# A change to a kernel

A Trainium2 kernel in raw Bass. Each change is traced through the code before it is run; then its result is given, and at the end why.

## The inputs

From the reference program:

~~~python
kernel_name = 'mk_seq_preln_d1_jaxref_r4_a0181b'
_drawn_inputs = setup_inputs
def setup_inputs(seed: int=0):
    np.random.seed(seed)
    _w = jnp.asarray
    def _L0_attn_setup():
        import jax, jax.numpy as jnp
        import numpy as np
        import math
        D_MODEL = 256
        NUM_HEADS = 16
        D_K = D_MODEL // NUM_HEADS
        THETA = 10000.0
        MAX_SEQ_LEN = 512
        B, S = (2, 512)
        def _trunc_normal(key, shape, std):
            x = jax.random.normal(key, shape, dtype=jnp.float32) * std
            return jnp.clip(x, -3.0 * std, 3.0 * std)
        def _rope(x):
            seq_len, d_k = (x.shape[-2], x.shape[-1])
            freqs = 1.0 / THETA ** (jnp.arange(0, d_k, 2, dtype=jnp.float32) / d_k)
            angles = jnp.arange(seq_len, dtype=jnp.float32)[:, None] * freqs[None, :]
            cos, sin = (jnp.cos(angles), jnp.sin(angles))
            x_even, x_odd = (x[..., 0::2], x[..., 1::2])
            x_even_rot = x_even * cos - x_odd * sin
            x_odd_rot = x_even * sin + x_odd * cos
            out = jnp.stack([x_even_rot, x_odd_rot], axis=-1)
            return out.reshape(x.shape)
        key = jax.random.key(seed)
        kx, kq, kk, kv, ko = jax.random.split(key, 5)
        std = math.sqrt(2.0 / (D_MODEL + D_MODEL))
        return {'x': jax.random.normal(kx, (B, S, D_MODEL), dtype=jnp.float32), 'Wq': _trunc_normal(kq, (D_MODEL, D_MODEL), std), 'Wk': _trunc_normal(kk, (D_MODEL, D_MODEL), std), 'Wv': _trunc_normal(kv, (D_MODEL, D_MODEL), std), 'Wo': _trunc_normal(ko, (D_MODEL, D_MODEL), std)}
    _L0_attn_in = _L0_attn_setup()
    def _L0_ffn_setup():
        import jax, jax.numpy as jnp
        import numpy as np
        B, S, D = (4, 512, 256)
        N_EXPERTS, EXPERT_SIZE = (16, 64)
        WIDTH = N_EXPERTS * EXPERT_SIZE
        key = jax.random.key(seed)
        k_x, k_w1, k_w2, k_g = jax.random.split(key, 4)
        x = jax.random.normal(k_x, (B, S, D), dtype=jnp.float32)
        w1 = jax.random.normal(k_w1, (D, WIDTH), dtype=jnp.float32) / np.sqrt(D).astype(np.float32)
        b1 = jnp.zeros((WIDTH,), dtype=jnp.float32)
        w2 = jax.random.normal(k_w2, (WIDTH, D), dtype=jnp.float32) / np.sqrt(WIDTH).astype(np.float32)
        b2 = jnp.zeros((D,), dtype=jnp.float32)
        return {'x': x, 'w1': w1, 'b1': b1, 'w2': w2, 'b2': b2}
    _L0_ffn_in = _L0_ffn_setup()
    _d = {'L0_attn_x': _L0_attn_in['x'], 'L0_attn_Wq': _L0_attn_in['Wq'], 'L0_attn_Wk': _L0_attn_in['Wk'], 'L0_attn_Wv': _L0_attn_in['Wv'], 'L0_attn_Wo': _L0_attn_in['Wo'], 'L0_ffn_w1': _L0_ffn_in['w1'], 'L0_ffn_b1': _L0_ffn_in['b1'], 'L0_ffn_w2': _L0_ffn_in['w2'], 'L0_ffn_b2': _L0_ffn_in['b2']}
    _x0 = _d['L0_attn_x']
    _d['L0_attn_x'] = jax.random.normal(jax.random.fold_in(jax.random.key(seed), 1), (4, 2048, 256), dtype=_x0.dtype)
    del _x0
    return _d
def setup_inputs(seed=0):
    import zlib
    import numpy as np
    out = dict(_drawn_inputs(seed))
    spreads = {'L0_ffn_b1': (0.0, 0.1), 'L0_ffn_b2': (0.0, 0.1)}
    factors = {}
    for name, (base, spread) in spreads.items():
        noise = np.random.default_rng([zlib.crc32(name.encode()), seed]).standard_normal(out[name].shape)
        drawn = base * np.exp(spread * noise) if base else spread * noise
        out[name] = jnp.asarray(drawn.astype(out[name].dtype))
    for name, factor in factors.items():
        out[name] = (out[name] * factor).astype(out[name].dtype)
    return out
~~~

## The kernel

This version passes the check below. Parts that the changes do not touch are left out, as marked.

~~~python
from contextlib import ExitStack
import numpy as np
import concourse.bass as bass
from concourse import mybir
ALU = mybir.AluOpType
ACT = mybir.ActivationFunctionType
AX = mybir.AxisListType
F32 = mybir.dt.float32
F16 = mybir.dt.float16
P = 128
B, S, D, H, F = 4, 2048, 256, 16, 1024
DK = D // H
CH = 512
NC = S // CH
TPC = CH // P
NCHUNK = B * NC
KD = D // P
KF = F // P
G = 4
NG = H // G
GC = G * DK
NIT = B * NG
EPS = 1e-5
SX = 64.0
SH = 16.0
SQK = SX * SX
ROLE_ROWS = 3 * DK
MAXROW = ROLE_ROWS
HROWS = 64
MROWS = 32
NP = G // 2
STEPS = [(c, kb) for c in range(NC) for kb in range(TPC * (c + 1))]
NS = len(STEPS)
CHUNK_END = [max(s for s in range(NS) if STEPS[s][0] == c) for c in range(NC)]
CHUNK_START = [min(s for s in range(NS) if STEPS[s][0] == c) for c in range(NC)]
HALF_STEP = CHUNK_END[NC // 2 - 1] + 1
PAIRS = NP * NS
NDIAG = NC * TPC
MASKED = -1e30
def is_diagonal(s):
    c, kb = STEPS[s]
    return kb >= TPC * c
def diagonals(s):
    return sum(is_diagonal(t) for t in range(s))
def terms(a_hi, a_lo, b_hi, b_lo):
    return ((a_hi, b_hi), (a_hi, b_lo), (a_lo, b_hi))
def load_m(sp, ops, qk_d, i, p):
    for j in range(G):
        rows = slice(MROWS * j, MROWS * j + DK)
        for qk, dst in ((0, ops.mq[rows, p]), (1, ops.mk[rows, p])):
            src = qk_d[bass.ds(i, 1), 0, qk, DK * j:DK * (j + 1), :].rearrange("a r t -> (a r) t")
            sp.dma_start(dst, src).then_inc(ops.m_in[p], 16)
def load_a(sp, ops, qk_d, i, p):
    for qk, roles in ((0, (0, 1, 0)), (1, (0, 0, 1))):
        for r, hl in enumerate(roles):
            for jj in range(2):
                rows = slice(HROWS * jj + DK * r, HROWS * jj + DK * (r + 1))
                dst = (ops.ak if qk else ops.aq)[rows, p]
                src = qk_d[bass.ds(i, 1), hl, qk].rearrange("a (jp jj r) t -> (a jj) r jp t", jj=2, r=DK)
                sp.dma_start(dst, src[jj]).then_inc(ops.a_in[p], 16)
def load_x(sp, ops, x, n, p):
    sp.dma_start(ops.xin[:, p], x[bass.ds(n * CH, CH), :].rearrange("(t p) d -> p t d", p=P)).then_inc(ops.x_in[p], 16)
def load_att(sp, ops, att_d, b, cc, p):
    for dst, hl in ((ops.att_hi, 0), (ops.att_lo, 1)):
        for g in range(NG):
            src = att_d[hl, bass.ds(NG * b + g, 1), :, cc * CH:(cc + 1) * CH].rearrange(
                "a (j r) t -> (a j) r t", r=2 * DK)[:, 0:DK, :]
            sp.dma_start(dst[GC * (g % 2):GC * (g % 2 + 1), p, g // 2, :], src).then_inc(ops.att_in[p], 16)
class Operands:
    def __init__(self, nc, ctx):
        self.mq = ctx.enter_context(nc.sbuf_tensor("mq", [P, 2, S], F16))
        self.mk = ctx.enter_context(nc.sbuf_tensor("mk", [P, 2, S], F16))
        self.aq = ctx.enter_context(nc.sbuf_tensor("aq", [P, 2, NP, S], F16))
        self.ak = ctx.enter_context(nc.sbuf_tensor("ak", [P, 2, NP, S], F16))
        self.ident = ctx.enter_context(nc.sbuf_tensor("ident_sb", [P, P], F32))
        self.mask = ctx.enter_context(nc.sbuf_tensor("mask_sb", [P, CH], F32))
        self.const_in = ctx.enter_context(nc.semaphore("const_in"))
        self.xin = ctx.enter_context(nc.sbuf_tensor("xin3", [P, 2, TPC, D], F32))
        self.att_hi = ctx.enter_context(nc.sbuf_tensor("att_hi", [P, 2, KD, CH], F16))
        self.att_lo = ctx.enter_context(nc.sbuf_tensor("att_lo", [P, 2, KD, CH], F16))
        self.x_in = [ctx.enter_context(nc.semaphore(f"x_in{p}")) for p in range(2)]
        self.att_in = [ctx.enter_context(nc.semaphore(f"att_in{p}")) for p in range(2)]
        self.m_in = [ctx.enter_context(nc.semaphore(f"m_in{p}")) for p in range(2)]
        self.a_in = [ctx.enter_context(nc.semaphore(f"a_in{p}")) for p in range(2)]
def stage1(nc, x, w_qkv, cos_d, sin_d, ident_d, mask_d, qk_d, v_d, ops):
    with ExitStack() as ctx:
        def sb(name, shape, dt):
            return ctx.enter_context(nc.sbuf_tensor(name, shape, dt))
        def sem(name):
            return ctx.enter_context(nc.semaphore(name))
        NW = 3 * D
# ... lines 92 to 111 left out
        ps = ctx.enter_context(nc.psum_tensor("s1_ps", [P, 8, CH], F32))
        XT_BANK, QK_BANK, V_BANK = 0, 2, 6
# ... lines 114 to 128 left out
        MANY = NC + 1
# ... lines 130 to 138 left out
        def _(sp):
            def load_x(n, p):
                sp.dma_start(xin[:, p], x[bass.ds(n * CH, CH), :].rearrange("(t p) d -> p t d", p=P)
                             ).then_inc(x_in[p], 16)
            for g in range(NG):
                sp.sem_inc(qk_out[g], 32)
            for pair in range(2):
                sp.sem_inc(v_out[pair], 16)
            load_x(0, 0)
            sp.dma_start(ops.ident[:], ident_d).then_inc(ident_in, 16)
            sp.dma_start(w_f[:], w_qkv.rearrange("(k p) n -> p k n", p=P)).then_inc(w_in, 16)
            load_x(1, 1)
            for dst, src in ((cos, cos_d), (sin, sin_d)):
                sp.dma_start(dst[:], src).then_inc(trig_in, 16)
            sp.dma_start(ops.mask[:], mask_d).then_inc(ops.const_in, 16)
            for n in range(2):
                sp.wait_ge(xn_done, n + 1)
                load_x(n + 2, n)
            def step(n, cc, b, first, left):
                for g in range(NG):
                    sp.wait_ge(rlo_done, NG * (n + 1) + g + 1)
                    for hl, src in ((1, r_lo), (0, r_hi)):
                        dst = qk_d[bass.ds(NG * b + g, 1), hl, :, :, cc * CH:(cc + 1) * CH].rearrange(
                            "a q r t -> (a q r) t")
                        sp.dma_start(dst, src[:, g, :]).then_inc(qk_out[g], 16)
                    if g == 1 and left > 4:
                        sp.wait_ge(xn_done, n + 3)
                        load_x(n + 4, cc % 2)
                for pair in range(2):
                    sp.wait_ge(v_copied, 2 * (n + 1) + pair + 1)
                    dst = v_d[:, TPC * cc + 2 * pair:TPC * cc + 2 * pair + 2, bass.ds(NG * b, NG), :].rearrange(
                        "p t g n -> p t (g n)")
                    sp.dma_start(dst, vst[:, pair].rearrange("p t h e -> p t (h e)")).then_inc(v_out[pair], 16)
                if left == NC:
                    sp.wait_ge(ops_preset, 4)
                    for i in range(2):
                        sp.wait_ge(qk_out[i], 32 * (NC + 1))
                        load_m(sp, ops, qk_d, i, i)
                if left == NC - 1:
                    load_a(sp, ops, qk_d, 0, 0)
            steps(step, sp)
            for g in range(NG):
                sp.wait_ge(qk_out[g], 32 * (NCHUNK + 1))
            for pair in range(2):
                sp.wait_ge(v_out[pair], 16 * (NCHUNK + 1))
        @block.tensor
        def _(pe):
            def transposes(n, p):
                pe.wait_ge(xn_done, n + 1)
                if not isinstance(n, int) or n > 0:
                    pe.wait_ge(xlo_done, n)
                for k in range(KD):
                    for t in range(TPC):
                        last = nc.tensor.transpose(ps[:, XT_BANK + k, t * P:(t + 1) * P],
                                                   xn[:, p, t, k * P:(k + 1) * P], ops.ident[:])
                last.then_inc(xt_ready, 1)
            def project_qk(n, p, g):
                pe.wait_ge(rot_read, NG * n + g + 1)
                mm = [(w, xt, k) for w, xt in terms(w_hi, w_lo, xt_hi, xt_lo) for k in range(KD)]
                for q, (w, xt, k) in enumerate(mm):
                    last = nc.tensor.matmul(ps[:, QK_BANK + g], w[:, k, 2 * GC * g:2 * GC * (g + 1)], xt[:, p, k],
                                            start=q == 0, stop=q == len(mm) - 1)
                last.then_inc(qk_ready, 1)
            def project_v(n, p):
                for pair in range(2):
                    pe.wait_ge(v_copied, 2 * n + pair + 1)
                    for t in range(2):
                        mm = [(xt, w, k) for xt, w in terms(xt_hi, xt_lo, w_hi, w_lo) for k in range(KD)]
                        for q, (xt, w, k) in enumerate(mm):
                            tt = 2 * pair + t
                            last = nc.tensor.matmul(ps[:, V_BANK + pair, t * D:(t + 1) * D],
                                                    xt[:, p, k, tt * P:(tt + 1) * P], w[:, k, 2 * D:3 * D],
                                                    start=q == 0, stop=q == len(mm) - 1)
                    last.then_inc(v_ready, 1)
            def step(n, cc, b, first, left):
                p = cc % 2
                pe.wait_ge(xlo_done, n + 1)
                project_qk(n, p, 0)
                project_qk(n, p, 1)
                if left > 1:
                    transposes(n + 1, 1 - p)
                project_qk(n, p, 2)
                project_qk(n, p, 3)
                project_v(n, p)
            pe.wait_ge(ident_in, 16)
            transposes(0, 0)
            pe.wait_ge(w_done, 1)
            steps(step, pe)
# ... lines 227 to 240 left out
            def invert_std(n, p):
                dve.wait_ge(std_done, n + 1)
                nc.vector.reciprocal(rstd[:, p, :], std[:, p, :]).then_inc(rstd_done, 1)
# ... lines 244 to 255 left out
            def split_rot(n, g):
                dve.wait_ge(rhi_done, NG * n + g + 1)
                nc.vector.tensor_tensor(r_lo[:, g], rot_a[:, g], r_hi[:, g], ALU.subtract).then_inc(rlo_done, 1)
# ... lines 259 to 297 left out
        def _(pool):
            nc.gpsimd.memset(vst[:], 1.0 / SX).then_inc(v_preset, 1)
            for buffer in (ops.mq, ops.mk, ops.aq):
                nc.gpsimd.memset(buffer[:].bitcast(F32), 0.0).then_inc(ops_preset, 1)
            pool.wait_ge(trig_in, 32)
            with pool.Fori(0, B) as b:
                for cc in range(NC):
                    for g in range(NG):
                        u = NG * (NC * b + cc) + g
                        tok = slice(cc * CH, (cc + 1) * CH)
                        pool.wait_ge(rot_read, u + 1 + NG)
                        nc.gpsimd.tensor_tensor(rot_b[:, g], rot_b[:, g], sin[:, tok], ALU.mult).then_inc(rotsin_done, 1)
                        pool.wait_ge(rotsin_done, u + 1)
                        nc.gpsimd.tensor_tensor(rot_a[:, g], rot_a[:, g], rot_b[:, g], ALU.add).then_inc(rot_done, 1)
        @block.scalar
        def _(act):
# ... lines 314 to 363 left out
            for n in range(2):
# ... lines 365 to 367 left out
                if n == 0:
                    act.wait_ge(w_in, 16)
                    nc.scalar.activation(w_hi[:], w_f[:], ACT.Copy, scale=SX).then_inc(whi_done, 1)
                    hi_xt(0, 0)
            act.wait_ge(v_preset, 1)
# ... lines 373 to 377 left out
def stage2(nc, x, qk_d, v_d, att_d, weight_ds, weights, ops):
    with ExitStack() as ctx:
        def sb(name, shape, dt):
            return ctx.enter_context(nc.sbuf_tensor(name, shape, dt))
        def sem(name):
            return ctx.enter_context(nc.semaphore(name))
        ident, mask = ops.ident, ops.mask
        mq, mk, aq, ak, m_in, a_in = ops.mq, ops.mk, ops.aq, ops.ak, ops.m_in, ops.a_in
        v = sb("s2_v", [P, 2, S // P, G, 2 * DK], F32)
        part = sb("s2_part", [P, 2, G, 8, NC], F32)
        qmax = sb("s2_qmax", [P, 2, G * 8], F32)
        nrow = sb("s2_nrow", [G * 8, 2, P], F16)
# ... lines 390 to 396 left out
        y_lo = sb("s2_y_lo", [P, 2, CH], F16)
        w_f = [sb(f"s2_w{q}_f", hi.shape, F32) for q, (hi, lo) in enumerate(weights)]
        ps = ctx.enter_context(nc.psum_tensor("s2_ps", [P, 8, CH], F32))
        M_BANK, NM, S_BANK, SB, O_BANK = 0, 2, 4, 3, 7
        A_DMAS = 2 * 3 * 2
        part_preset = sem("s2_part_preset")
        v_in = [sem(f"s2_v_in{p}") for p in range(2)]
        m_ready, m_read = sem("s2_m_ready"), sem("s2_m_read")
# ... lines 405 to 410 left out
        ot_done, rsum_done, yt_done = sem("s2_ot_done"), sem("s2_rsum_done"), sem("s2_yt_done")
        y_done, yhi_done, ylo_done = sem("s2_y_done"), sem("s2_yhi_done"), sem("s2_ylo_done")
        y_out = [sem(f"s2_y_out{p}") for p in range(2)]
        M_BEFORE, M_ITER = PAIRS + 1, PAIRS + 2
        ROWS2_STEP, ROWS1_STEP = CHUNK_START[1] + 1, HALF_STEP + 1
        TURN_STEP = [CHUNK_START[2] + 2, CHUNK_START[2] + 5, CHUNK_START[3] + 3, CHUNK_START[1] + 1]
        BACK, SPLIT = 2, 4
        LATE = NC - 1
        ST = G * NS
        def m_use(i, s, pair):
            return M_BEFORE + i * M_ITER + NP * s + pair + (s > ROWS2_STEP) + (s > ROWS1_STEP)
        def rows_use(i, half):
            s = (ROWS1_STEP, ROWS2_STEP)[half]
            return M_BEFORE + i * M_ITER + NP * (s + 1) + (half == 0)
        assert 2 * M_ITER % NM == 0
        def bank_of(p, local):
            return M_BANK + 2 * ((M_BEFORE + p * M_ITER + local) % NM)
        def m_bank(p, s, pair):
            return bank_of(p, NP * s + pair + (s > ROWS2_STEP) + (s > ROWS1_STEP))
        def rows_bank(p, half):
            s = (ROWS1_STEP, ROWS2_STEP)[half]
            return bank_of(p, NP * (s + 1) + (half == 0))
        def second_rows_use(i, last):
            return M_BEFORE + i * M_ITER if last else rows_use(i, 1)
        def second_rows_bank(p, last):
            return bank_of(p, 0) if last else rows_bank(p, 1)
        def s_bank(s, j):
            return S_BANK + (G * s + j) % SB
        def read_before(i, s, j):
            u = G * s + j
            last_in_bank = u - SB if u >= SB else max(t for t in range(ST) if t % SB == u) - ST
            return ST * i + last_in_bank + 1
        def qtile(s):
            c, kb = STEPS[s]
            if is_diagonal(s):
                return TPC * (c + 1) - 1 - (kb - TPC * c), c
            return TPC * c + kb // c, kb % c
        block = ctx.enter_context(nc.Block())
        @block.sync
        def _(sp):
            def load_v(i, p):
                sp.dma_start(v[:, p].rearrange("p k j e -> p k (j e)"),
                             v_d[:, :, bass.ds(i, 1), :].rearrange("p k a n -> p k (a n)")).then_inc(v_in[p], 16)
            def rows(i, p, half, use):
                sp.wait_ge(m_read, NM + use + 1)
                for j in range(G):
                    row = HROWS * (j % 2) + MAXROW
                    sp.dma_start(aq[row:row + 1, p, j // 2, half * S // 2:(half + 1) * S // 2],
                                 nrow[8 * j:8 * j + 8, half, :]).then_inc(rows_in[half], 16)
            def store(i, c):
                sp.wait_ge(ylo_done, NC * i + c + 1 + 2)
                for hl, src in ((1, y_lo), (0, y_hi)):
                    dst = att_d[hl, bass.ds(i, 1), :, c * CH:(c + 1) * CH].rearrange("a p t -> (a p) t")
                    sp.dma_start(dst, src[:, c % 2]).then_inc(y_out[c % 2], 16)
            def iteration(i, p, first=False, last=False, load2=True):
                if load2:
                    sp.wait_ge(m_ready, M_BEFORE + i * M_ITER)
                    load_m(sp, ops, qk_d, i + 2, p)
                rows(i, p, 1, second_rows_use(i, last))
                if not first:
                    store(i - 1, NC - 1)
                if not last:
                    if not first:
                        sp.wait_ge(pv_done, NS * i + 2)
                    load_a(sp, ops, qk_d, i + 1, 1 - p)
                    load_v(i + 1, 1 - p)
                store(i, 0)
                if not last:
                    rows(i + 1, 1 - p, 0, rows_use(i, 0))
                if last:
                    for q in range(2):
                        sp.wait_ge(y_out[q], 32 * NG * NC // 2)
                    for n in range(2):
                        load_x(sp, ops, x, n, n)
                        load_att(sp, ops, att_d, 0, n, n)
                store(i, 1)
                store(i, 2)
            load_v(0, 0)
            for dst, src in zip(w_f, weight_ds):
                sp.dma_start(dst[:], src.rearrange("(k p) n -> p k n", p=P)).then_inc(w_in, 16)
            rows(0, 0, 0, M_BEFORE - 1)
            iteration(0, 0, first=True)
            for i in range(1, NIT - 3, 2):
                iteration(i, 1)
                iteration(i + 1, 0)
            iteration(NIT - 3, 1)
            iteration(NIT - 2, 0, load2=False)
            iteration(NIT - 1, 1, last=True, load2=False)
            store(NIT - 1, NC - 1)
            for p in range(2):
                sp.wait_ge(y_out[p], 16 * 2 * NIT * NC // 2)
        @block.tensor
        def _(pe):
            def max_pair(p, s, pair, use, bank):
                qt, kc = qtile(s)
                w = min(CH, (qt + 1) * P - kc * CH)
                pe.wait_ge(m_read, use + 1)
                for jj in range(2):
                    row = MROWS * (2 * pair + jj)
                    last = nc.tensor.matmul(ps[:, bank + jj, 0:w], mq[row:row + MROWS, p, qt * P:(qt + 1) * P],
                                            mk[row:row + MROWS, p, kc * CH:kc * CH + w], start=True, stop=True)
                last.then_inc(m_ready, 1)
            def max_rows(half, use, bank, qmax_count):
                pe.wait_ge(qmax_done, qmax_count)
                pe.wait_ge(m_read, use + 1)
                nc.tensor.transpose(ps[0:G * 8, bank, 0:P], qmax[:, half, :], ident[:]).then_inc(m_ready, 1)
            def score_tile(i, p, s, j):
                c, kb = STEPS[s]
                q0 = max(0, kb - TPC * c) * P
                pe.wait_ge(p_done, G + read_before(i, s, j))
                rows = slice(HROWS * (j % 2), HROWS * (j % 2 + 1))
                nc.tensor.matmul(ps[:, s_bank(s, j), q0:CH], ak[rows, p, j // 2, kb * P:(kb + 1) * P],
                                 aq[rows, p, j // 2, c * CH + q0:(c + 1) * CH], start=True, stop=True
                                 ).then_inc(s_ready, 1)
            def pv_step(i, p, s):
                c, kb = STEPS[s]
                q0 = max(0, kb - TPC * c) * P
                if kb == 0:
                    pe.wait_ge(o_copied, NC * i + c)
                if is_diagonal(s):
                    pe.wait_ge(mask_done, G * (NDIAG * i + diagonals(s) + 1))
                else:
                    pe.wait_ge(p_done, ST * i + G * s + G + G)
                for j in range(G):
                    last = nc.tensor.matmul(ps[32 * j:32 * j + 32, O_BANK, q0:CH], v[:, p, kb, j, :],
                                            prob[:, s % 2, j, q0:CH], start=kb == 0, stop=kb == TPC * (c + 1) - 1)
                last.then_inc(pv_done, 1)
            def iteration(i, p, use, first=False, last=False):
                pe.wait_ge(a_in[p], A_DMAS * 16 * (use + 1))
                pe.wait_ge(v_in[p], 16 * (use + 1))
                pe.wait_ge(rows_in[0], 16 * G * (i + 1))
                for s in range(NS):
                    if s == HALF_STEP:
                        pe.wait_ge(rows_in[1], 16 * G * (i + 1))
                    if not last:
                        if s == 0:
                            pe.wait_ge(m_in[1 - p], 128 * (use + (1 if p else 0) + 1))
                        max_pair(1 - p, s, 0, m_use(i, s, 0), m_bank(p, s, 0))
                    for j in range(SB):
                        score_tile(i, p, s, j)
                    if s > 0:
                        pv_step(i, p, s - 1)
                    elif not first:
                        pv_step(i - 1, 1 - p, NS - 1)
                    score_tile(i, p, s, G - 1)
                    if not last:
                        max_pair(1 - p, s, 1, m_use(i, s, 1), m_bank(p, s, 1))
                    if s == ROWS2_STEP:
                        max_rows(1, second_rows_use(i, last), second_rows_bank(p, last),
                                 2 * i + 2)
                    if s == ROWS1_STEP and not last:
                        max_rows(0, rows_use(i, 0), rows_bank(p, 0), 2 * i + 3)
            pe.wait_ge(m_in[0], 128)
            for s in range(NS):
                for pair in range(NP):
                    use = NP * s + pair + (s > ROWS1_STEP)
                    max_pair(0, s, pair, use, M_BANK + 2 * (use % NM))
                if s == ROWS1_STEP:
                    use = NP * (s + 1)
                    max_rows(0, use, M_BANK + 2 * (use % NM), 1)
            iteration(0, 0, 0, first=True)
            for u in range(NIT // 2 - 1):
                iteration(2 * u + 1, 1, u)
                iteration(2 * u + 2, 0, u + 1)
            iteration(NIT - 1, 1, NIT // 2 - 1, last=True)
            pv_step(NIT - 1, 1, NS - 1)
        @block.vector
        def _(dve):
            def max_of_pair(s, pair, use, bank):
                qt, kc = qtile(s)
                w = min(CH, (qt + 1) * P - kc * CH)
                dve.wait_ge(m_ready, use + 1)
                if kc < qt // TPC:
                    nc.vector.tensor_reduce(part[:, qt // 8, 2 * pair:2 * pair + 2, qt % 8, kc], ps[:, bank:bank + 2, 0:w],
                                            AX.X, ALU.max).then_inc(m_read, 1)
                    return
                for jj in range(2):
                    dve.sem_inc(masking, 1)
                    last = nc.vector.tensor_tensor_reduce(
                        out=ps[:, bank + jj, 0:w], in0=ps[:, bank + jj, 0:w], in1=mask[:, CH - w:CH], scale=1.0,
                        scalar=MASKED, op0=ALU.add, op1=ALU.max,
                        accum_out=part[:, qt // 8, 2 * pair + jj, qt % 8, kc:kc + 1])
                last.then_inc(m_read, 1)
            def max_of_half(half, read):
                dve.wait_ge(m_read, read)
                nc.vector.tensor_reduce(qmax[:, half, :], part[:, half].rearrange("p j q k -> p (j q) k"), AX.X, ALU.max
                                        ).then_inc(qmax_done, 1)
            def rows_out(i, half, use, bank):
                dve.wait_ge(m_ready, use + 1)
                dve.wait_ge(rows_in[half], 16 * G * i)
                nc.vector.tensor_scalar(nrow[:, half, :], ps[0:G * 8, bank, 0:P], -1.0 / SQK, None, ALU.mult
                                        ).then_inc(m_read, 1)
            def turn(i, c):
                dve.wait_ge(o_copied, NC * i + c + 1)
                nc.vector.transpose(ot[:, c % 2].rearrange("p b r -> p (b r)"), o_sb[:, c % 2]).then_inc(ot_done, 1)
            def invert_sums(i, c):
                dve.wait_ge(ot_done, NC * i + c + 1)
                nc.vector.reciprocal(rsum[:, c % 2, :], ot[:, c % 2, :, DK]).then_inc(rsum_done, 1)
            def turn_back(i, c):
                dve.wait_ge(yt_done, NC * i + c + 1)
                nc.vector.transpose(y_sb[:, c % 2], yt[:, c % 2].rearrange("p b r -> p (b r)")).then_inc(y_done, 1)
            def iteration(i, p, first=False, last=False):
                for s in range(NS):
                    for pair in range(NP):
                        if not last:
                            max_of_pair(s, pair, m_use(i, s, pair), m_bank(p, s, pair))
                        if pair == 0:
                            for c in range(NC):
                                if s == TURN_STEP[c] + 1 and not (first and c == LATE):
                                    invert_sums(i - (c == LATE), c)
                    if s == ROWS2_STEP - 1:
                        max_of_half(1, NM + M_BEFORE + i * M_ITER)
                    if s == ROWS2_STEP:
                        rows_out(i, 1, second_rows_use(i, last), second_rows_bank(p, last))
                    if s == HALF_STEP and not last:
                        max_of_half(0, NM + m_use(i, HALF_STEP, 0))
                    if s == ROWS1_STEP and not last:
                        rows_out(i + 1, 0, rows_use(i, 0), rows_bank(p, 0))
                    for c in range(NC):
                        if first and c == LATE:
                            continue
                        if s == TURN_STEP[c]:
                            turn(i - (c == LATE), c)
                        if s == TURN_STEP[c] + BACK:
                            turn_back(i - (c == LATE), c)
            dve.sem_inc(m_read, NM)
            nc.vector.memset(part[:], -3e38).then_inc(part_preset, 1)
            dve.wait_ge(ops.const_in, 16)
            dve.wait_ge(part_preset, 1)
            for s in range(NS):
                for pair in range(NP):
                    use = NP * s + pair + (s > ROWS1_STEP)
                    max_of_pair(s, pair, use, M_BANK + 2 * (use % NM))
                if s == HALF_STEP:
                    max_of_half(0, NM + NP * HALF_STEP)
                if s == ROWS1_STEP:
                    use = NP * (s + 1)
                    rows_out(0, 0, use, M_BANK + 2 * (use % NM))
            iteration(0, 0, first=True)
            for u in range(NIT // 2 - 1):
                iteration(2 * u + 1, 1)
                iteration(2 * u + 2, 0)
            iteration(NIT - 1, 1, last=True)
            turn(NIT - 1, LATE)
            invert_sums(NIT - 1, LATE)
            turn_back(NIT - 1, LATE)
        @block.scalar
        def _(act):
            def copy_o(i, c):
                act.wait_ge(pv_done, NS * i + CHUNK_END[c] + 1 + 2)
                act.wait_ge(ylo_done, NC * i + c + 1)
                nc.scalar.copy(o_sb[:, c % 2], ps[:, O_BANK]).then_inc(o_copied, 1)
            def y_split(i, c):
                act.wait_ge(y_done, NC * i + c + 1)
                act.wait_ge(y_out[c % 2], 32 * (2 * i + c // 2))
                nc.scalar.copy(y_hi[:, c % 2], y_sb[:, c % 2]).then_inc(yhi_done, 1)
            def iteration(i, first=False):
                for s in range(NS):
                    c, kb = STEPS[s]
                    q0 = max(0, kb - TPC * c) * P
                    act.wait_ge(pv_done, NS * i + s + 1)
                    for j in range(G):
                        act.wait_ge(s_ready, ST * i + G * s + j + 1)
                        nc.scalar.activation(prob[:, s % 2, j, q0:CH], ps[:, s_bank(s, j), q0:CH], ACT.Exp,
                                             scale=1.0 / (SQK * DK ** 0.5)).then_inc(p_done, 1)
                    if s == 0 and not first:
                        copy_o(i - 1, NC - 1)
                    for cc in range(NC):
                        if cc != LATE and s == CHUNK_END[cc] + 1:
                            copy_o(i, cc)
                        if s == TURN_STEP[cc] + SPLIT and not (first and cc == LATE):
                            y_split(i - (cc == LATE), cc)
            act.sem_inc(p_done, G)
            iteration(0, first=True)
            for u in range(NIT // 2 - 1):
                iteration(2 * u + 1)
                iteration(2 * u + 2)
            iteration(NIT - 1)
            copy_o(NIT - 1, NC - 1)
            y_split(NIT - 1, NC - 1)
# ... lines 691 to 708 left out
            def y_split(i, c):
                pool.wait_ge(yhi_done, NC * i + c + 1)
                nc.gpsimd.tensor_tensor(y_lo[:, c % 2], y_sb[:, c % 2], y_hi[:, c % 2], ALU.subtract).then_inc(ylo_done, 1)
            def iteration(i, first=False):
                for s in range(NS):
                    if is_diagonal(s):
                        mask_step(i, s)
                    for c in range(NC):
                        if first and c == LATE:
                            continue
                        if s == TURN_STEP[c] + 1:
                            divide(i - (c == LATE), c)
                        if s == TURN_STEP[c] + SPLIT:
                            y_split(i - (c == LATE), c)
# ... lines 723 to 736 left out
def stage3(nc, x, att_d, weights, b1, b2, out, ops):
    with ExitStack() as ctx:
        def sb(name, shape, dt):
            return ctx.enter_context(nc.sbuf_tensor(name, shape, dt))
        def sem(name):
            return ctx.enter_context(nc.semaphore(name))
# ... lines 743 to 747 left out
        ident, xin, att_hi, att_lo, x_in, att_in = ops.ident, ops.xin, ops.att_hi, ops.att_lo, ops.x_in, ops.att_in
# ... lines 749 to 759 left out
        ps = ctx.enter_context(nc.psum_tensor("s3_ps", [P, 8, CH], F32))
        A_BANK, XT_BANK, H_BANK, Y_BANK = 0, 2, 4, 6
# ... lines 762 to 769 left out
        NPAIR = NCHUNK // 2
        block = ctx.enter_context(nc.Block())
        @block.sync
        def _(sp):
            def step(b, cc, last):
                n, p = NC * b + cc, cc % 2
                if not (last and cc >= NC - 2):
                    sp.wait_ge(x2_done, 2 * (n + 1) + 2)
                    load_x(sp, ops, x, n + 2, p)
                    if cc + 2 < NC:
                        load_att(sp, ops, att_d, b, cc + 2, p)
                    else:
                        load_att(sp, ops, att_d, b + 1, cc + 2 - NC, p)
                for pair in range(2):
                    sp.wait_ge(y_done, 2 * n + pair + 1 + 2)
                    sp.dma_start(out[bass.ds(n * CH + pair * 2 * P, 2 * P), :].rearrange("(t p) d -> p t d", p=P),
                                 y[:, p, 2 * pair:2 * pair + 2]).then_inc(y_out[p], 16)
            sp.dma_start(b1_in[:], b1).then_inc(w_in, 16)
            sp.dma_start(b2_all[:], b2.rearrange("(a d) -> a d", a=1).to_broadcast([P, D])).then_inc(w_in, 16)
            with sp.Fori(0, B - 1) as b:
                for cc in range(NC):
                    step(b, cc, False)
            for cc in range(NC):
                step(B - 1, cc, True)
            for p in range(2):
                sp.wait_ge(y_out[p], 32 * (NPAIR + 1))
# ... lines 796 to 929 left out
        def _(act):
            def std_of(n, p):
                act.wait_ge(mv_done, n + 1)
                nc.scalar.activation(std[:, p, :], mv[:, p, :, 1], ACT.Sqrt, bias=eps[:], scale=1.0 / SX ** 2
                                     ).then_inc(std_done, 1)
            def hi_xt(n, p):
                act.wait_ge(xt_ready, n + 1)
                for k in range(KD):
                    last = nc.scalar.copy(xt_hi[:, p, k], ps[:, XT_BANK + k])
                last.then_inc(xhi_done, 1)
            def relu(n, f):
                act.wait_ge(h_ready, KF * n + f + 1)
                act.wait_ge(hlo_done, KF * n + f + 1)
                nc.scalar.activation(h_f[:, f % 2], ps[:, H_BANK + f % 2], ACT.Relu, bias=b1_s[:, f:f + 1],
                                     scale=SH / SQK).then_inc(h_done, 1)
            def step(n, p, last=False):
                for f in range(KF):
                    relu(n, f)
                if not last:
                    std_of(n + 1, 1 - p)
                    hi_xt(n + 1, 1 - p)
            act.sem_inc(h_done, 2)
            act.wait_ge(preset, 2)
            std_of(0, 0)
            hi_xt(0, 0)
            with act.Fori(0, NPAIR - 1) as u:
                step(2 * u, 0)
                step(2 * u + 1, 1)
            step(NCHUNK - 2, 0)
            step(NCHUNK - 1, 1, last=True)
        @block.gpsimd
        def _(pool):
            def add_b2(n, p):
                pool.wait_ge(x2_done, 2 * (n + 1) + 2)
                if not isinstance(n, int) or n > 1:
                    pool.wait_ge(y_done, 2 * n)
                for t in range(TPC):
                    last = nc.gpsimd.tensor_tensor(x2b[:, p, t], x2[:, p, t], b2_all[:], ALU.add)
                last.then_inc(x2b_done, 1)
            pool.wait_ge(w_in, 32)
            add_b2(0, 0)
            add_b2(1, 1)
            with pool.Fori(1, NPAIR) as u:
                add_b2(2 * u, 0)
                add_b2(2 * u + 1, 1)
def layer(nc, x, wqkv, wo, w1, b1, w2, b2, cos_d, sin_d, ident_d, mask_d, out):
    qk_d = nc.dram_tensor("qk_scratch", (NIT, 2, 2, GC, S), F16, kind="Internal").ap()
    v_d = nc.dram_tensor("v_scratch", (P, S // P, NIT, G * 2 * DK), F32, kind="Internal").ap()
    att_d = nc.dram_tensor("att_scratch", (2, NIT, P, S), F16, kind="Internal").ap()
    with ExitStack() as ctx:
        weights = [[ctx.enter_context(nc.sbuf_tensor(f"{name}_{part}", [P, k, n], F16)) for part in ("hi", "lo")]
# ... lines 981 to 993 left out
    mask = np.concatenate([np.zeros((P, CH - P)), np.where(r[None, :] > r[:, None], MASKED, 0.0)], axis=1)
    return {"cos": cos, "sin": sin, "ident": np.eye(P, dtype=np.float32), "mask": mask.astype(np.float32)}
def kernel(L0_attn_x, L0_attn_Wq, L0_attn_Wk, L0_attn_Wv, L0_attn_Wo, L0_ffn_w1, L0_ffn_b1, L0_ffn_w2, L0_ffn_b2):
# ... lines 997 to 1012 left out
    args = [nc.dram_tensor(name, a.shape, mybir.dt.from_np(a.dtype), kind="ExternalInput").ap()
            for name, a in arrays.items()]
    out = nc.dram_tensor("out", (B * S, D), F32, kind="ExternalOutput").ap()
# ... lines 1016 to 1019 left out
~~~

## The check

Each version is built for the chip and then run in the instruction-level simulator with its race detector on. The run must end, and the outputs must be finite and agree with the reference within bounds. A version can fail by a data race, a semaphore race, a deadlock, NaN or inf, wrong values, a read of memory that it has not written, or a refusal by the build. The simulator fills memory that was never written with NaN and refuses most reads of bytes that still belong to an earlier tile.

## Change 1, to the kernel above

~~~diff
--- before.py
+++ after.py
@@ -27,14 +27,13 @@
 ROLE_ROWS = 3 * DK
 MAXROW = ROLE_ROWS
 HROWS = 64
-MROWS = 32
 NP = G // 2
 STEPS = [(c, kb) for c in range(NC) for kb in range(TPC * (c + 1))]
 NS = len(STEPS)
 CHUNK_END = [max(s for s in range(NS) if STEPS[s][0] == c) for c in range(NC)]
 CHUNK_START = [min(s for s in range(NS) if STEPS[s][0] == c) for c in range(NC)]
 HALF_STEP = CHUNK_END[NC // 2 - 1] + 1
-PAIRS = NP * NS
+UNITS = G * NS
 NDIAG = NC * TPC
 MASKED = -1e30
 def is_diagonal(s):
@@ -46,8 +45,8 @@
     return ((a_hi, b_hi), (a_hi, b_lo), (a_lo, b_hi))
 def load_m(sp, ops, qk_d, i, p):
     for j in range(G):
-        rows = slice(MROWS * j, MROWS * j + DK)
-        for qk, dst in ((0, ops.mq[rows, p]), (1, ops.mk[rows, p])):
+        rows = slice(HROWS * (j % 2), HROWS * (j % 2) + DK)
+        for qk, dst in ((0, ops.mq[rows, p, j // 2]), (1, ops.mk[rows, p, j // 2])):
             src = qk_d[bass.ds(i, 1), 0, qk, DK * j:DK * (j + 1), :].rearrange("a r t -> (a r) t")
             sp.dma_start(dst, src).then_inc(ops.m_in[p], 16)
 def load_a(sp, ops, qk_d, i, p):
@@ -68,8 +67,8 @@
             sp.dma_start(dst[GC * (g % 2):GC * (g % 2 + 1), p, g // 2, :], src).then_inc(ops.att_in[p], 16)
 class Operands:
     def __init__(self, nc, ctx):
-        self.mq = ctx.enter_context(nc.sbuf_tensor("mq", [P, 2, S], F16))
-        self.mk = ctx.enter_context(nc.sbuf_tensor("mk", [P, 2, S], F16))
+        self.mq = ctx.enter_context(nc.sbuf_tensor("mq", [P, 2, NP, S], F16))
+        self.mk = ctx.enter_context(nc.sbuf_tensor("mk", [P, 2, NP, S], F16))
         self.aq = ctx.enter_context(nc.sbuf_tensor("aq", [P, 2, NP, S], F16))
         self.ak = ctx.enter_context(nc.sbuf_tensor("ak", [P, 2, NP, S], F16))
         self.ident = ctx.enter_context(nc.sbuf_tensor("ident_sb", [P, P], F32))
@@ -397,7 +396,7 @@
         y_lo = sb("s2_y_lo", [P, 2, CH], F16)
         w_f = [sb(f"s2_w{q}_f", hi.shape, F32) for q, (hi, lo) in enumerate(weights)]
         ps = ctx.enter_context(nc.psum_tensor("s2_ps", [P, 8, CH], F32))
-        M_BANK, NM, S_BANK, SB, O_BANK = 0, 2, 4, 3, 7
+        M_BANK, NM, S_BANK, SB, O_BANK = 0, 4, 4, 3, 7
         A_DMAS = 2 * 3 * 2
         part_preset = sem("s2_part_preset")
         v_in = [sem(f"s2_v_in{p}") for p in range(2)]
@@ -411,29 +410,26 @@
         ot_done, rsum_done, yt_done = sem("s2_ot_done"), sem("s2_rsum_done"), sem("s2_yt_done")
         y_done, yhi_done, ylo_done = sem("s2_y_done"), sem("s2_yhi_done"), sem("s2_ylo_done")
         y_out = [sem(f"s2_y_out{p}") for p in range(2)]
-        M_BEFORE, M_ITER = PAIRS + 1, PAIRS + 2
+        ROWS_TILES = 2
+        M_BEFORE, M_ITER = UNITS + ROWS_TILES, UNITS + 2 * ROWS_TILES
         ROWS2_STEP, ROWS1_STEP = CHUNK_START[1] + 1, HALF_STEP + 1
         TURN_STEP = [CHUNK_START[2] + 2, CHUNK_START[2] + 5, CHUNK_START[3] + 3, CHUNK_START[1] + 1]
         BACK, SPLIT = 2, 4
         LATE = NC - 1
         ST = G * NS
-        def m_use(i, s, pair):
-            return M_BEFORE + i * M_ITER + NP * s + pair + (s > ROWS2_STEP) + (s > ROWS1_STEP)
+        def rows_before(s):
+            return ROWS_TILES * ((s > ROWS2_STEP) + (s > ROWS1_STEP))
+        def m_use(i, s, j):
+            return M_BEFORE + i * M_ITER + G * s + j + rows_before(s)
         def rows_use(i, half):
             s = (ROWS1_STEP, ROWS2_STEP)[half]
-            return M_BEFORE + i * M_ITER + NP * (s + 1) + (half == 0)
-        assert 2 * M_ITER % NM == 0
-        def bank_of(p, local):
-            return M_BANK + 2 * ((M_BEFORE + p * M_ITER + local) % NM)
-        def m_bank(p, s, pair):
-            return bank_of(p, NP * s + pair + (s > ROWS2_STEP) + (s > ROWS1_STEP))
-        def rows_bank(p, half):
-            s = (ROWS1_STEP, ROWS2_STEP)[half]
-            return bank_of(p, NP * (s + 1) + (half == 0))
+            return M_BEFORE + i * M_ITER + G * (s + 1) + ROWS_TILES * (half == 0)
         def second_rows_use(i, last):
             return M_BEFORE + i * M_ITER if last else rows_use(i, 1)
-        def second_rows_bank(p, last):
-            return bank_of(p, 0) if last else rows_bank(p, 1)
+        def first_use(s, j):
+            return G * s + j + ROWS_TILES * (s > ROWS1_STEP)
+        def bank_of(use):
+            return M_BANK + use % NM
         def s_bank(s, j):
             return S_BANK + (G * s + j) % SB
         def read_before(i, s, j):
@@ -452,7 +448,7 @@
                 sp.dma_start(v[:, p].rearrange("p k j e -> p k (j e)"),
                              v_d[:, :, bass.ds(i, 1), :].rearrange("p k a n -> p k (a n)")).then_inc(v_in[p], 16)
             def rows(i, p, half, use):
-                sp.wait_ge(m_read, NM + use + 1)
+                sp.wait_ge(m_read, NM + use + ROWS_TILES)
                 for j in range(G):
                     row = HROWS * (j % 2) + MAXROW
                     sp.dma_start(aq[row:row + 1, p, j // 2, half * S // 2:(half + 1) * S // 2],
@@ -501,19 +497,22 @@
                 sp.wait_ge(y_out[p], 16 * 2 * NIT * NC // 2)
         @block.tensor
         def _(pe):
-            def max_pair(p, s, pair, use, bank):
+            def max_pair(p, s, pair, use):
                 qt, kc = qtile(s)
                 w = min(CH, (qt + 1) * P - kc * CH)
-                pe.wait_ge(m_read, use + 1)
                 for jj in range(2):
-                    row = MROWS * (2 * pair + jj)
-                    last = nc.tensor.matmul(ps[:, bank + jj, 0:w], mq[row:row + MROWS, p, qt * P:(qt + 1) * P],
-                                            mk[row:row + MROWS, p, kc * CH:kc * CH + w], start=True, stop=True)
-                last.then_inc(m_ready, 1)
-            def max_rows(half, use, bank, qmax_count):
+                    rows = slice(HROWS * jj, HROWS * (jj + 1))
+                    if is_diagonal(s):
+                        pe.wait_ge(m_read, use + jj + 1)
+                    elif jj == 0:
+                        pe.wait_ge(m_read, use + 2)
+                    nc.tensor.matmul(ps[:, bank_of(use + jj), 0:w], mq[rows, p, pair, qt * P:(qt + 1) * P],
+                                     mk[rows, p, pair, kc * CH:kc * CH + w], start=True, stop=True).then_inc(m_ready, 1)
+            def max_rows(half, use, qmax_count):
                 pe.wait_ge(qmax_done, qmax_count)
-                pe.wait_ge(m_read, use + 1)
-                nc.tensor.transpose(ps[0:G * 8, bank, 0:P], qmax[:, half, :], ident[:]).then_inc(m_ready, 1)
+                pe.wait_ge(m_read, use + ROWS_TILES)
+                nc.tensor.transpose(ps[0:G * 8, bank_of(use), 0:P], qmax[:, half, :], ident[:]
+                                    ).then_inc(m_ready, ROWS_TILES)
             def score_tile(i, p, s, j):
                 c, kb = STEPS[s]
                 q0 = max(0, kb - TPC * c) * P
@@ -535,40 +534,40 @@
                     last = nc.tensor.matmul(ps[32 * j:32 * j + 32, O_BANK, q0:CH], v[:, p, kb, j, :],
                                             prob[:, s % 2, j, q0:CH], start=kb == 0, stop=kb == TPC * (c + 1) - 1)
                 last.then_inc(pv_done, 1)
-            def iteration(i, p, use, first=False, last=False):
+            def value_step(i, p, s):
+                if s > 0:
+                    pv_step(i, p, s - 1)
+                elif i > 0:
+                    pv_step(i - 1, 1 - p, NS - 1)
+            def iteration(i, p, use, last=False):
                 pe.wait_ge(a_in[p], A_DMAS * 16 * (use + 1))
                 pe.wait_ge(v_in[p], 16 * (use + 1))
                 pe.wait_ge(rows_in[0], 16 * G * (i + 1))
                 for s in range(NS):
                     if s == HALF_STEP:
                         pe.wait_ge(rows_in[1], 16 * G * (i + 1))
+                    score_tile(i, p, s, 0)
+                    score_tile(i, p, s, 1)
                     if not last:
                         if s == 0:
                             pe.wait_ge(m_in[1 - p], 128 * (use + (1 if p else 0) + 1))
-                        max_pair(1 - p, s, 0, m_use(i, s, 0), m_bank(p, s, 0))
-                    for j in range(SB):
-                        score_tile(i, p, s, j)
-                    if s > 0:
-                        pv_step(i, p, s - 1)
-                    elif not first:
-                        pv_step(i - 1, 1 - p, NS - 1)
-                    score_tile(i, p, s, G - 1)
+                        max_pair(1 - p, s, 0, m_use(i, s, 0))
+                    score_tile(i, p, s, 2)
+                    score_tile(i, p, s, 3)
                     if not last:
-                        max_pair(1 - p, s, 1, m_use(i, s, 1), m_bank(p, s, 1))
+                        max_pair(1 - p, s, 1, m_use(i, s, 2))
+                    value_step(i, p, s)
                     if s == ROWS2_STEP:
-                        max_rows(1, second_rows_use(i, last), second_rows_bank(p, last),
-                                 2 * i + 2)
+                        max_rows(1, second_rows_use(i, last), 2 * i + 2)
                     if s == ROWS1_STEP and not last:
-                        max_rows(0, rows_use(i, 0), rows_bank(p, 0), 2 * i + 3)
+                        max_rows(0, rows_use(i, 0), 2 * i + 3)
             pe.wait_ge(m_in[0], 128)
             for s in range(NS):
                 for pair in range(NP):
-                    use = NP * s + pair + (s > ROWS1_STEP)
-                    max_pair(0, s, pair, use, M_BANK + 2 * (use % NM))
+                    max_pair(0, s, pair, first_use(s, 2 * pair))
                 if s == ROWS1_STEP:
-                    use = NP * (s + 1)
-                    max_rows(0, use, M_BANK + 2 * (use % NM), 1)
-            iteration(0, 0, 0, first=True)
+                    max_rows(0, G * (s + 1), 1)
+            iteration(0, 0, 0)
             for u in range(NIT // 2 - 1):
                 iteration(2 * u + 1, 1, u)
                 iteration(2 * u + 2, 0, u + 1)
@@ -576,30 +575,31 @@
             pv_step(NIT - 1, 1, NS - 1)
         @block.vector
         def _(dve):
-            def max_of_pair(s, pair, use, bank):
+            def max_of_step(s, pair, use):
                 qt, kc = qtile(s)
                 w = min(CH, (qt + 1) * P - kc * CH)
-                dve.wait_ge(m_ready, use + 1)
-                if kc < qt // TPC:
-                    nc.vector.tensor_reduce(part[:, qt // 8, 2 * pair:2 * pair + 2, qt % 8, kc], ps[:, bank:bank + 2, 0:w],
-                                            AX.X, ALU.max).then_inc(m_read, 1)
+                if not is_diagonal(s):
+                    dve.wait_ge(m_ready, use + 2)
+                    nc.vector.tensor_reduce(part[:, qt // 8, 2 * pair:2 * pair + 2, qt % 8, kc],
+                                            ps[:, bank_of(use):bank_of(use) + 2, 0:w], AX.X, ALU.max).then_inc(m_read, 2)
                     return
                 for jj in range(2):
+                    bank = bank_of(use + jj)
+                    dve.wait_ge(m_ready, use + jj + 1)
                     dve.sem_inc(masking, 1)
-                    last = nc.vector.tensor_tensor_reduce(
-                        out=ps[:, bank + jj, 0:w], in0=ps[:, bank + jj, 0:w], in1=mask[:, CH - w:CH], scale=1.0,
+                    nc.vector.tensor_tensor_reduce(
+                        out=ps[:, bank, 0:w], in0=ps[:, bank, 0:w], in1=mask[:, CH - w:CH], scale=1.0,
                         scalar=MASKED, op0=ALU.add, op1=ALU.max,
-                        accum_out=part[:, qt // 8, 2 * pair + jj, qt % 8, kc:kc + 1])
-                last.then_inc(m_read, 1)
+                        accum_out=part[:, qt // 8, 2 * pair + jj, qt % 8, kc:kc + 1]).then_inc(m_read, 1)
             def max_of_half(half, read):
                 dve.wait_ge(m_read, read)
                 nc.vector.tensor_reduce(qmax[:, half, :], part[:, half].rearrange("p j q k -> p (j q) k"), AX.X, ALU.max
                                         ).then_inc(qmax_done, 1)
-            def rows_out(i, half, use, bank):
-                dve.wait_ge(m_ready, use + 1)
+            def rows_out(i, half, use):
+                dve.wait_ge(m_ready, use + ROWS_TILES)
                 dve.wait_ge(rows_in[half], 16 * G * i)
-                nc.vector.tensor_scalar(nrow[:, half, :], ps[0:G * 8, bank, 0:P], -1.0 / SQK, None, ALU.mult
-                                        ).then_inc(m_read, 1)
+                nc.vector.tensor_scalar(nrow[:, half, :], ps[0:G * 8, bank_of(use), 0:P], -1.0 / SQK, None, ALU.mult
+                                        ).then_inc(m_read, ROWS_TILES)
             def turn(i, c):
                 dve.wait_ge(o_copied, NC * i + c + 1)
                 nc.vector.transpose(ot[:, c % 2].rearrange("p b r -> p (b r)"), o_sb[:, c % 2]).then_inc(ot_done, 1)
@@ -609,11 +609,11 @@
             def turn_back(i, c):
                 dve.wait_ge(yt_done, NC * i + c + 1)
                 nc.vector.transpose(y_sb[:, c % 2], yt[:, c % 2].rearrange("p b r -> p (b r)")).then_inc(y_done, 1)
-            def iteration(i, p, first=False, last=False):
+            def iteration(i, first=False, last=False):
                 for s in range(NS):
                     for pair in range(NP):
                         if not last:
-                            max_of_pair(s, pair, m_use(i, s, pair), m_bank(p, s, pair))
+                            max_of_step(s, pair, m_use(i, s, 2 * pair))
                         if pair == 0:
                             for c in range(NC):
                                 if s == TURN_STEP[c] + 1 and not (first and c == LATE):
@@ -621,11 +621,11 @@
                     if s == ROWS2_STEP - 1:
                         max_of_half(1, NM + M_BEFORE + i * M_ITER)
                     if s == ROWS2_STEP:
-                        rows_out(i, 1, second_rows_use(i, last), second_rows_bank(p, last))
+                        rows_out(i, 1, second_rows_use(i, last))
                     if s == HALF_STEP and not last:
                         max_of_half(0, NM + m_use(i, HALF_STEP, 0))
                     if s == ROWS1_STEP and not last:
-                        rows_out(i + 1, 0, rows_use(i, 0), rows_bank(p, 0))
+                        rows_out(i + 1, 0, rows_use(i, 0))
                     for c in range(NC):
                         if first and c == LATE:
                             continue
@@ -639,18 +639,13 @@
             dve.wait_ge(part_preset, 1)
             for s in range(NS):
                 for pair in range(NP):
-                    use = NP * s + pair + (s > ROWS1_STEP)
-                    max_of_pair(s, pair, use, M_BANK + 2 * (use % NM))
+                    max_of_step(s, pair, first_use(s, 2 * pair))
                 if s == HALF_STEP:
-                    max_of_half(0, NM + NP * HALF_STEP)
+                    max_of_half(0, NM + G * HALF_STEP)
                 if s == ROWS1_STEP:
-                    use = NP * (s + 1)
-                    rows_out(0, 0, use, M_BANK + 2 * (use % NM))
-            iteration(0, 0, first=True)
-            for u in range(NIT // 2 - 1):
-                iteration(2 * u + 1, 1)
-                iteration(2 * u + 2, 0)
-            iteration(NIT - 1, 1, last=True)
+                    rows_out(0, 0, G * (s + 1))
+            for i in range(NIT):
+                iteration(i, first=i == 0, last=i == NIT - 1)
             turn(NIT - 1, LATE)
             invert_sums(NIT - 1, LATE)
             turn_back(NIT - 1, LATE)
~~~

### Trace

1. Hunks in order.
 - Constants: `MROWS` and `PAIRS` go; `UNITS = G * NS`.
 - `load_m`: partition rows 64*(j%2), plane j//2 of `mq`/`mk`.
 - `Operands`: `mq`, `mk` become [P, 2, NP, S] F16.
 - `NM` 2 to 4, with a use now one bank rather than two.
 - Index functions: `ROWS_TILES = 2`, new `m_use`, `rows_use`, `first_use`, `bank_of`.
 - SP `rows`: wait `NM + use + ROWS_TILES` on `m_read`.
 - PE: `max_pair` signals per matmul, `max_rows` adds 2 to `m_ready`, order of scores, maxima and values changed.
 - DVE: `max_of_step`, `rows_out` count `m_read` in banks; the iteration loop is rewritten.

2. Constants. STEPS holds 4+8+12+16, so NS = 40, UNITS = 160, HALF_STEP = 12, ROWS2_STEP = 5, ROWS1_STEP = 13. M_BEFORE = 162, M_ITER = 164. The prologue makes 40*4 max uses plus one rows tile of 2 = 162; an iteration makes 160 + 2*2 = 164. Both agree.

3. Are uses contiguous? Prologue: step 13 ends at use 55, `max_rows(0, G * (s + 1), 1)` takes 56 and 57, `first_use(14, 0)` = 56+2 = 58. Iteration, offsets from M_BEFORE + i*M_ITER: step 5 takes 20..23, rows half 1 takes 24, 25, step 6 starts 24+2 = 26; step 13 takes 54..57, rows half 0 is 56+2 = 58, step 14 starts 56+4 = 60; step 39 ends at 163. No gap or overlap.

4. Does the two-bank slice wrap? `ps[:, bank_of(use):bank_of(use) + 2, 0:w]` has use = even number always (162, 164i, 4s, 2*pair, 0/2/4), so the bank is 0 or 2. Slices are 0:2 or 2:4, clear of score banks 4..6 and O bank 7.

5. Could PE overwrite an unread bank? `dve.sem_inc(m_read, NM)` gives 4. Use u reuses the bank of u-4, whose read brings `m_read` to 4+(u-4)+1 = u+1. Diagonal: `pe.wait_ge(m_read, use + jj + 1)`, exact for each bank. Off-diagonal: use+2 covers both. Rows: `use + ROWS_TILES` covers the pair of slots. A non-diagonal reduce adds 2 only when it ends, so an odd value is never claimed early. DVE is strict FIFO, so the counter rises in use order.

6. Could DVE read early? Off-diagonal waits `use + 2` on `m_ready`, diagonal `use + jj + 1`, rows `use + ROWS_TILES`, each the count after that write. The Trainium skill's TensorE page states that matmuls start and complete in program order, so a total names a definite prefix. In the diagonal case DVE rewrites bank use while PE writes use+1; these are separate banks, which the PSUM page allows.

7. Different row tiles into one bank? jj = 0 is rows 0:64 and jj = 1 rows 64:128, so they may run together, but their banks are use%4 and use%4+1. Successive writers of one bank are separated by the `m_read` wait. Score tiles alternate row halves too, over three banks, each reuse gated by `p_done`. No same-bank pair remains.

8. Are all 64 contracted rows written? `load_m` fills 16 rows of each half in both planes: j=0,1 go to plane 0, j=2,3 to plane 1. Rows 16..63 and 80..127 come from `nc.gpsimd.memset(buffer[:].bitcast(F32), 0.0)` over the whole buffer, and SP waits `ops_preset` 4 before loading. Destination [16, 2048] matches the source `(a r) t`. Eight DMAs of 16 make 128, the unchanged wait. Head 2*pair+jj sits at half jj, plane pair, matching `mq[rows, p, pair]` and `part[..., 2 * pair + jj, ...]`.

9. Reload of `mq`: SP waits `m_ready` at M_BEFORE + i*M_ITER before `load_m(i + 2, p)`. Group i's last max is the last use before that total (163 in the iteration ahead, 161 in the prologue), so the reads have finished.

10. `max_of_half`. Half 1 at step 4 waits 4+162+164i, every read of group i; steps 0..4 write qt below 8, so half 0 only. Half 0 at step 12 waits 4+162+164i+48+2: reads through step 11 and the first rows tile. Prologue: 4+48. In the last iteration the total is 4+162+15*164, exactly the half 1 wait, and `second_rows_use` gives use 162+15*164, needing use+2, with use+4 present. SP then waits 4+use+2, reached when `rows_out` adds 2.

11. Deadlock from moving values after score 3? Score (s,3) reuses the bank of (s,0), so needs that exp; ACT first waits `pv_done` at 40i+s+1. The final `copy_o` needs 16*40+2 against 640 value steps, so the passing code presets 2 in lines left out. The exp of step s therefore needs value step s-2, issued in PE step s-1, earlier in the queue. At s = 0 it needs value step 38 of i-1, also earlier. No cycle here.

12. `copy_o(i, c)` sits on ACT after the exps of CHUNK_END+1, and the next exps follow it. It needs value step CHUNK_END, issued at the end of that same PE step, whose scores need no exps later than its own. Its `ylo_done` wait concerns the chunk two back: for c=1 at step 12 that is the previous LATE chunk, split at step 9; for c=2 at 24, chunk 0 split at 18. `max_rows` follows value step 4, which needs the chunk 0 copy at ACT step 4. DVE waits at step 5 in `rows_out`, and its `turn` comes later, so no wait runs back. `max_pair` at step s now follows scores needing exps of s-1 only. `turn` at 14, 17, 27, 5 reads copies from steps 4, 12, 24, 0. This closes.

13. `value_step` skips only i=0, s=0; the trailing `pv_step(NIT - 1, 1, NS - 1)` remains. `load_a` and `load_v` still wait `pv_done` 40i+2, which covers all of group i-1 and the scores ahead of it.

14. Space: `mq` and `mk` go from 8 to 16 KiB each, 16 KiB more per partition. Operands printed total about 82.5 KiB. Stage totals lie partly in left-out lines, so the sum cannot be formed; visible shapes suggest roughly 185 of the approximately 208 KiB usable for stage 1.

15. Operands: `tensor_tensor_reduce` still has one PSUM input plus an SBUF mask; the matmul outputs are at most 512 fp32, one bank. The `masking` increments are still one per unit; its waiters, if any, are not printed.

16. Forecast: no fault is found. The riskiest access is the per-bank PE write beside the in-place DVE masking, closed by `pe.wait_ge(m_read, use + jj + 1)` with NM = 4 and even pair starts. The residual risk is SBUF space in unseen lines. A pass is expected.

Verdict before the run: it passes the check (chance of passing: 88 in 100).

### Result

The version deadlocked.

~~~text
DeadlockException: Deadlock detected!
simulate(): machine quiescent with 9 timeline(s) still parked — deadlock:
  Core 0: SP waits for DVE, DVE waits for PE, PE waits for SP.
  The program has branches, so an instruction said to be still to come may never run.
  Core 0: SP is stuck at I-2763 (DMACopy, kernel.py:454): s2_m_read (Sem148) is 166 and must be >= 167. DVE I-33099 (ISA, kernel.py:590) would add 1, but comes 2 instructions after I-16685, where DVE is stuck; 1710 more instructions would add to it.
  Core 0: DVE is stuck at I-16685 (EventSemaphore, just before kernel.py:590): s2_m_ready (Sem147) is 162 and must be >= 163. PE I-3758 (Matmult, kernel.py:509) would add 1, but comes 4 instructions after I-3752, where PE is stuck; 2430 more instructions would add to it.
  Core 0: PE is stuck at I-3752 (EventSemaphore, just before kernel.py:521): s2_rows_in0 (Sem156) is 0 and must be >= 64. SP I-2763 (DMACopy, kernel.py:454) would add 16, but SP is stuck at it; 63 more instructions would add to it.
  Core 0: ACT is stuck at I-21548 (Activation, kernel.py:669): s2_s_ready (Sem158) is 0 and must be >= 1. PE I-3753 (Matmult, kernel.py:521) would add 1, but comes 1 instruction after I-3752, where PE is stuck; 2559 more instructions would add to it.
  Core 0: PL is stuck at I-27711 (EventSemaphore, just 
~~~

## Trying a fix

SP is parked in the first `rows` call, on `s2_m_read`: 166, needed 167. DVE presets NM = 4, and the prologue reads 40*4 maxima plus a rows tile worth 2, so 166 is all it gives. `rows(0, 0, 0, M_BEFORE - 1)` passes 161, and the changed wait `NM + use + ROWS_TILES` asks for 4+161+2 = 167. The next read is DVE's first of iteration 0, needing `s2_m_ready` 163; PE would supply that after its wait for `s2_rows_in0` 64, which only SP's stuck DMAs feed. ACT waits on PE's score; the PL line is cut. The change widened the wait to two slots but left the caller's 1. The first call has to ask for exactly the prologue total, so its base becomes `M_BEFORE - ROWS_TILES`. The shared wait suits the other callers, which pass a rows tile's first slot.

~~~diff
--- before.py
+++ after.py
@@ -485,5 +485,5 @@
             for dst, src in zip(w_f, weight_ds):
                 sp.dma_start(dst[:], src.rearrange("(k p) n -> p k n", p=P)).then_inc(w_in, 16)
-            rows(0, 0, 0, M_BEFORE - 1)
+            rows(0, 0, 0, M_BEFORE - ROWS_TILES)
             iteration(0, 0, first=True)
             for i in range(1, NIT - 3, 2):
~~~

The wait becomes 4+160+2 = 166, which the prologue reaches without iteration 0; `nrow` half 0 was written well before that. The four DMAs then give `s2_rows_in0` its 64 and PE goes on. Later `rows` calls use 186+164i and 220+164i, whose reads supply the full counts. No buffer or count is added. A pass is likely; what remains is a hidden fault in the reordered values or the left-out lines, none of which has run yet. Chance of passing: 88 in 100.

The patched version passed the check.

The run confirms that the prologue's wait was the one fault the check saw; the patched version was not run on a chip. The patch cures it and keeps an older surplus order: "has to ask for exactly the prologue total" is too strong, since the tile's own read brings 62. In "186+164i", the last iteration uses 2622 instead. "none of which has run yet" is false: stage 1 and the prologue's maxima had run.

## Why change 1 failed

A wait must be reachable by increments that do not depend on what follows it; the threshold follows from `rows` and the count each read adds. Before change 1 the argument was 80 and the wait 2 + 80 + 1 = 83 = NM + M_BEFORE, the prologue's total. A chip would hang too (not run); the Trainium skill's page on debugging hangs lists unsatisfiable semaphore waits as a cause.

The trace in hindsight. No step visited the call `rows(0, 0, 0, M_BEFORE - 1)`. Step 1 recorded the new wait `NM + use + ROWS_TILES`, and step 10 put numbers into it only for the last iteration, where `second_rows_use` gives a true rows use. The prologue's caller was silently taken to pass such a use as well.

Step 2 already had the prologue's total and step 5 the preset, which together cap `m_read` before iteration 0. Step 3 had even placed the rows tile at uses 56 and 57, which shows that 161 is not its start: it is the last single bank.

Step 11 looked for deadlock only around the moved value steps, so its "No cycle here" did not cover PE's wait on `rows_in[0]` at the start of iteration 0. The forecast of a pass in step 16 rested on that gap. Apart from this fault, step 12's "scores needing exps of s-1 only" holds only for a step's first `max_pair`: the second follows score (s,3), which, as step 11 says, needs the exp of (s,0). The patched version keeps that order and passes, so this did no harm.

To carry over. When a change alters a shared wait or the counts that its semaphore is measured in, evaluate every caller of the edited wait, unedited ones included, and compare each threshold with the total that can be reached before the waiter's own output is needed.
